# A change to a kernel

A Trainium2 kernel in raw Bass. Each change is traced through the code before it is run; then its result is given, and at the end why.

## The kernel

This version passes the check below. Parts that the changes do not touch are left out, as marked.

~~~python
from contextlib import ExitStack
import numpy as np
import concourse.bass as bass
from concourse import mybir
ALU = mybir.AluOpType
ACT = mybir.ActivationFunctionType
AX_X = mybir.AxisListType.X
F32 = mybir.dt.float32
F32R = mybir.dt.float32r
U32 = mybir.dt.uint32
P = 128
NB, T, D = 8, 512, 128
NQ = T // P
NE = 8
HC = 4
HEADS, HD, NG = 16, 8, 4
LN_EPS = 1e-5
SM_SCALE = float(1.0 / np.sqrt(np.float32(D)))
BN_SCALE = float(1.0 / np.float32(np.sqrt(1.0 + 1e-5)))
CH = T // 4
NLV = 9
# ... lines 22 to 28 stand in the diff
        self.place = {n: i for i, n in enumerate(names)}
        self.n = 0
    def one(self, name, lane=0):
        assert self.n % (len(self.place) * self.lanes) == self.place[name] * self.lanes + lane, name
        self.n += 1
        return self.sem, 1
    def at(self, name, rnd, lane=0):
        return self.sem, (rnd * len(self.place) + self.place[name]) * self.lanes + lane + 1
class Count:
    def __init__(self, sem):
        self.sem, self.n = sem, 0
    def one(self, by=1):
        self.n += by
        return self.sem, by
# ... lines 43 to 49 left out
def build(nc, a, out):
    V, A, PE, G, S = nc.vector, nc.scalar, nc.tensor, nc.gpsimd, nc.sync
    ctx = ExitStack()
    def sem(name):
        return ctx.enter_context(nc.semaphore(name))
    def sb(name, shape, dt=F32, c=ctx):
        return c.enter_context(nc.sbuf_tensor(name, shape, dt))
    bank = [ctx.enter_context(nc.psum_tensor(f"bank{i}", [P, T], F32)) for i in range(8)]
    def tt(o, x, y, op):
        return V.tensor_tensor(o, x, y, op)
    def ts(o, x, s1, s2, op0, op1=None):
        return V.tensor_scalar(o, x, s1, s2, op0, op1) if op1 is not None else V.tensor_scalar(o, x, s1, s2, op0)
    def stt(o, x, s, y, op0, op1):
        return V.scalar_tensor_tensor(out=o, in0=x, scalar=s, in1=y, op0=op0, op1=op1)
    def mm(o, l, r, start=True, stop=True):
        return PE.matmul(o, l, r, start=start, stop=stop)
    def fence(*events):
        for eng in (PE, V, A, G, S):
            for ev in events:
                eng.wait_ge(ev.sem, ev.n)
    X = sb("X", [P, NB * NQ, D])
    XNT = sb("XNT", [P, NB, T])
    ST = sb("ST", [P, NB, T])
    cv = sb("cv", [P, NCV])
# ... lines 74 to 87 stand in the diff
        M[n] = sb(n, list(s))
    def col(c, n=P):
        return cv[0:n, c:c + 1]
    def working(c, tag, names, ways):
        sets = []
        for k in range(ways):
            w = {n: sb(f"{n}_{k}_{tag}", [P, T], c=c) for n in names}
            for n, s in {"st": [P, NQ, 6], "mv": [P, NQ, 2], "rstd": [P, 2, NQ], "xn": [P, NQ, D],
                         "lg": [P, NQ, NE], "mx": [P, NQ, 8], "ixf": [P, NQ, 2], "sel": [P, NQ, NE],
                         "sel2": [P, NQ, NE], "ee": [P, NQ, NE], "zz": [P, 4, NQ], "w8": [P, NQ, NE]}.items():
                w[n] = sb(f"{n}_{k}_{tag}", s, c=c)
            w["ix"] = sb(f"ix_{k}_{tag}", [P, NQ, 8], U32, c=c)
# ... lines 100 to 105 stand in the diff
        return X[:, b * NQ:(b + 1) * NQ, :]
    def bn_stats(w, b):
        for q in range(NQ):
            last = V.bn_stats(w["st"][:, q, :], X[:, b * NQ + q, :])
        return last
    def bn_aggr(w):
        for q in range(NQ):
            last = V.bn_aggr(w["mv"][:, q, :], w["st"][:, q, :])
        return last
    def normed(w, b):
        for q in range(NQ):
            last = ts(w["xn"][:, q, :], X[:, b * NQ + q, :],
                      w["mv"][:, q, 0:1], w["rstd"][:, 1, q:q + 1], ALU.subtract, ALU.mult)
        return last
    def variance(w):
        return G.tensor_scalar(w["rstd"][:, 0, :], w["mv"][:, :, 1], LN_EPS, None, ALU.add)
    def rootinv(w):
        return G.tensor_tensor(w["rstd"][:, 1, :], w["rstd"][:, 0, :], expo[:], ALU.pow)
    def turned(dst, src):
        for q in range(NQ):
            last = PE.transpose(dst[:, q * P:(q + 1) * P], src(q), ident[:])
        return last
    def route(name, w, src, dst, bias=None, kind=""):
        lg, mx, ix, ixf, sel, sel2, ee, zz = (w[n] for n in ("lg", "mx", "ix", "ixf", "sel", "sel2", "ee", "zz"))
# ... lines 130 to 166 left out
    in_sem, w0_sem, w1_sem = Count(sem("loaded_in")), Count(sem("loaded_w0")), Count(sem("loaded_w1"))
    S.dma_start(X[:], a["x"].rearrange("b (q p) d -> p (b q) d", p=P)).then_inc(*in_sem.one(16))
    S.dma_start(cv[:], a["cv"]).then_inc(*in_sem.one(16))
    S.dma_start(ident[:], a["ident"]).then_inc(*in_sem.one(16))
    S.dma_start(iota[:], a["iota"].rearrange("p (q e) -> p q e", q=NQ)).then_inc(*in_sem.one(16))
    for n in ("l0_bw", "l0_rw", "l0_wo"):
        S.dma_start(M[n][:], a[n]).then_inc(*in_sem.one(16))
# ... lines 174 to 184 left out
    STEPS = T // NB
    bxs = sb("bxs", [P, 2, STEPS, NB], c=ph0)
    hs = sb("hs", [P, 2, STEPS, NB], c=ph0)
    h0 = sb("h0", [P, NB], c=ph0)
    ub = sb("ub", [P, NB], c=ph0)
# ... lines 190 to 205 stand in the diff
    pool0 = Events(sem("prep_pool"), ("var", "rstd"), 4)
    decay_sem, expo_sem = sem("decay_ready"), sem("expo_ready")
    chain_u, chain_h = sem("chain_u"), sem("chain_h")
    for eng in (PE, V, A, G):
        eng.wait_ge(*in_sem.now())
    def prep_pe():
        for r in range(2):
            for k in range(4):
                PE.wait_ge(*dve0.at("xn", r, k))
                if r:
                    PE.wait_ge(*act0.at("bxc", r - 1, k))
                turned(sets0[k]["B"][0], lambda q: sets0[k]["xn"][:, q, :]).then_inc(*pe0.one("xnT", k))
            for k in range(4):
                PE.wait_ge(*act0.at("xf", r, k))
                mm(sets0[k]["B"][0][:], M["l0_bw"][:], XNT[:, 4 * r + k, :]).then_inc(*pe0.one("bx", k))
            for k in range(4):
# ... lines 222 to 226 left out
                last.then_inc(*pe0.one("logits", k))
    def prep_act():
        A.wait_ge(decay_sem, 1)
        A.activation(decay[:, 1:2], decay[:, 0:1], ACT.Exp, scale=-1.0).then_inc(decay_sem, 1)
# ... lines 231 to 413 left out
                tt(x_tiles(4 * r + k), x_tiles(4 * r + k), tokens(w["sg"][:]), ALU.add).then_inc(*dve1.one("x", k))
# ... lines 415 to 419 left out
    for eng in (PE, V, A, G):
# ... lines 421 to 504 left out
    def l1_dve():
# ... lines 506 to 510 left out
        for r in range(2):
            lanes = [(k, sets1[k], 4 * r + k) for k in range(4)]
# ... lines 513 to 522 left out
                V.tensor_tensor_scan(w["t1"][0:32, :], ab[:], w["B"][1][0:32, :], 0.0, ALU.mult, ALU.add
                                     ).then_inc(*dve2.one("h", k))
# ... lines 525 to 567 left out
            for k, w, b in lanes:
                V.wait_ge(*pe2.at("f3", r, k))
                ts(w["t1"][:], w["B"][1][:], col(C_L1BO), 0.3, ALU.add, ALU.mult).then_inc(*dve2.one("f4", k))
            for k, w, b in lanes:
                V.wait_ge(*dve2.at("f4", r, k))
                tt(w["t1"][:], w["t1"][:], w["xf"][:], ALU.add).then_inc(*dve2.one("f5", k))
            for k, w, b in lanes:
                V.wait_ge(*act2.at("sg", r, k))
                tt(w["sT"][:], w["sT"][:], w["t1"][:], ALU.mult).then_inc(*dve2.one("p", k))
            for k, w, b in lanes:
                V.wait_ge(*pe2.at("pT", r, k))
                tt(x_tiles(b), x_tiles(b), tokens(w["B"][0][:]), ALU.add).then_inc(*dve2.one("x", k))
    def l1_pool():
        for r in range(2):
            for k in range(4):
                G.wait_ge(*dve2.at("aggr", r, k))
                variance(sets1[k]).then_inc(*pool2.one("var", k))
            for k in range(4):
                G.wait_ge(*pool2.at("var", r, k))
                rootinv(sets1[k]).then_inc(*pool2.one("rstd", k))
    l1_pe()
    l1_act()
    l1_dve()
    l1_pool()
    ph1.close()
    l1s.close()
# ... lines 594 to 898 stand in the diff
        S.dma_start(wt[:], a[n]).then_inc(*w3_sem.one(16))
    ph3 = ExitStack()
# ... lines 901 to 907 stand in the diff
    def mix2_pe():
        for r in range(2):
            lanes = [(k, sets3[k], 4 * r + k) for k in range(4)]
            for k, w, b in lanes:
                for q in range(NQ):
                    last = mm(w["B"][1][:, q * NE:(q + 1) * NE], XNT[:, b, q * P:(q + 1) * P], M["l2_gw"][:])
                last.then_inc(*pe4.one("logits", k))
            for k, w, b in lanes:
                PE.wait_ge(*dve4.at("w", r, k))
                if r:
                    PE.wait_ge(*dve4.at("x", r - 1, k))
                for q in range(NQ):
                    last = PE.transpose(w["B"][0][0:NE, q * P:(q + 1) * P], w["w8"][:, q, :], ident[:])
                last.then_inc(*pe4.one("w8T", k))
            for k, w, b in lanes:
# ... lines 923 to 925 left out
                last.then_inc(*pe4.one("eb", k))
            for i in range(2 * NQ):
                q, h = divmod(i, 2)
                for k, w, b in lanes:
                    if i == 1:
                        PE.wait_ge(*act4.at("gt", r, k))
                    if i >= 2:
# ... lines 933 to 941 stand in the diff
            for k, w, b in lanes:
                A.wait_ge(*dve4.at("shift", r, k))
                A.activation(w["ee"][:], w["ee"][:], ACT.Exp).then_inc(*act4.one("exp", k))
            for k, w, b in lanes:
                A.wait_ge(*pe4.at("w8T", r, k))
                A.copy(w["w8T"][:], w["B"][0][0:NE, :]).then_inc(*act4.one("w8", k))
            for k, w, b in lanes:
                A.wait_ge(*pe4.at("eb", r, k))
                A.copy(w["gt"][:], w["B"][1][:]).then_inc(*act4.one("gt", k))
            for k, w, b in lanes:
                A.wait_ge(*dve4.at("a73", r, k))
                A.activation(w["sg"][:], w["gt"][:], ACT.Silu).then_inc(*act4.one("sg", k))
    def mix2_dve():
        steps = ROUTER["masked"]
        for r in range(2):
            lanes = [(k, sets3[k], 4 * r + k) for k in range(4)]
            for i, name in enumerate(steps):
                for k, w, b in lanes:
                    if name == "lg":
                        V.wait_ge(*pe4.at("logits", r, k))
                    else:
                        V.wait_ge(*dve4.at(steps[i - 1], r, k))
                    if name == "ps":
                        V.wait_ge(*act4.at("exp", r, k))
                    route(name, w, w["B"][1], w["w8"][:], M["l2_gb"][:].rearrange("p (q e) -> p q e", q=NQ)
                          ).then_inc(*dve4.one(name, k))
            for i in range(2 * NQ):
                q, h = divmod(i, 2)
                for e in range(4):
                    for k, w, b in lanes:
                        if e:
                            V.wait_ge(*dve4.at(f"a{i}{e - 1}", r, k))
                        else:
                            V.wait_ge(*pe4.at(f"e{i}", r, k))
                            if i == 0:
                                V.wait_ge(*act4.at("gt", r, k))
                            if h:
                                V.wait_ge(*dve4.at(f"a{i - 1}3", r, k))
                        gq = tokens(w["gt"][:])[:, q, :]
# ... lines 981 to 989 stand in the diff
    mix2_pe()
    mix2_act()
    mix2_dve()
    ph3.close()
# ... lines 994 to 1008 left out
    one = sb("one", [1, P], c=ph4)
# ... lines 1010 to 1042 left out
    for m in range(2):
        PE.wait_ge(*pw_dve.now())
        for s in range(4):
            for t in range(s, 4):
                src = ident[0:32, 0:32] if t == s else car[m][:, 32 * (t - s - 1):32 * (t - s)]
# ... lines 1048 to 1054 left out
    for eng in (PE, A, V):
        eng.wait_ge(*pw_dve.now())
    both = ("xs", "gate", "ssm", "e") + tuple(f"sh{k}" for k in range(7)) + ("h", "c", "o")
    pe5 = Events(sem("mixer_matmul"), ("xnT",) + tuple(f"{n}_{m}" for m in range(2) for n in both) + ("c14", "c5"))
    act5 = Events(sem("mixer_act"), ("xf", "pad_0", "gs_0", "u_0", "pad_1", "gs_1", "u_1"))
    both = ("cv0", "cv1", "cv2", "cv3", "hx", "he") + tuple(f"he{k}" for k in range(7)) + ("hf", "cu", "y", "x")
# ... lines 1061 to 1063 left out
    def mixer_pe(b):
# ... lines 1065 to 1068 left out
        for m in range(2):
            src = XNT[:, b, :] if m == 0 else w4["xres"][:]
# ... lines 1071 to 1132 left out
    def mixer_dve(b):
        t1, u, gs, xres = w4["t1"], w4["u"], w4["gs"], w4["xres"]
# ... lines 1135 to 1142 left out
        for m in range(2):
# ... lines 1144 to 1182 left out
            src, dst = (XNT[:, b, :], xres[:]) if m == 0 else (xres[:], cpad[:, 1:T + 1])
# ... lines 1184 to 1219 left out
        for _ in side:
# ... lines 1221 to 1227 left out
        for _ in side:
# ... lines 1229 to 1270 left out
        for _ in side:
# ... lines 1272 to 1292 left out
        for _ in side:
# ... lines 1294 to 1337 left out
        for _ in side:
# ... lines 1339 to 1343 left out
        tt(x_tiles(b), x_tiles(b), tokens(w5["sg"][:]), ALU.add).then_inc(x5, 1)
# ... lines 1345 to 1349 left out
        for _ in mixer_act(0):
# ... lines 1351 to 1360 left out
    def layer3_sp():
        scale_sp()
        for b in range(NB):
            S.wait_ge(x5, b + 1)
            S.dma_start(out[b].rearrange("(q p) d -> p q d", p=P), x_tiles(b)).then_inc(out_sem, 16)
        S.wait_ge(out_sem, 16 * NB)
# ... lines 1367 to 1373 left out
_OUT_SHAPE = (NB, T, D)
def _rope():
    inv = (1.0 / np.float32(10000.0) ** (np.arange(0, D, 2, dtype=np.float32) / np.float32(D))).astype(np.float32)
    ang = (np.arange(T, dtype=np.float32)[:, None] * inv[None, :]).astype(np.float32)
# ... lines 1378 to 1385 stand in the diff
    swk = np.arange(32).reshape(-1, 2)[:, ::-1].reshape(-1)
    z = np.zeros(P, np.float32)
    a = {"x": i["L0_attn_x"], "l0_wo": t(i["L0_attn_Wo"].T), "l0_bw": t(i["L0_attn_B_w"].T),
         "l0_rw": t(i["L0_ffn_router_w"].T)}
    cols = [i["L0_attn_A"], i["L0_attn_bo"], np.tile(i["L1_attn_A"], 4), i["L1_attn_D"], i["L1_ffn_bp1"],
            i["L1_ffn_bo"], np.concatenate([i["L3_attn_c1_b"], z[0:64]]), z]
    for m in ("m1", "m2"):
        g = lambda n: i[f"L3_attn_{m}_{n}"]
        cols += [g("in_b")[0:D], g("in_b")[D:], g("conv_b")] + [g("conv_w")[:, 0, k] for k in range(4)]
# ... lines 1395 to 1407 stand in the diff
    a["l1_wp1"], a["l1_wp2"], a["l1_wo"] = i["L1_ffn_Wp1"], i["L1_ffn_Wp2"], i["L1_ffn_Wo"]
    a["l1_bp2"] = np.tile(i["L1_ffn_bp2"], (P, 1))
    b1 = i["L1_ffn_b1"].reshape(NE, 2, P).transpose(2, 1, 0)
# ... lines 1411 to 1431 stand in the diff
    a["l3_rw"] = i["L3_ffn_router_w"]
    a["l3_wv"], a["l3_w"] = i["L3_ffn_wv"].transpose(1, 0, 2), i["L3_ffn_w"].transpose(1, 0, 2)
    a["l3_w1"] = i["L3_ffn_w1"].reshape(NE, HC, P, D).transpose(2, 0, 1, 3).reshape(P, NE, T)
    a["l3_sv"], a["l3_s"] = i["L3_ffn_sv"][:, 0, :], i["L3_ffn_s"][:, 0, :]
# ... lines 1436 to 1447 left out
~~~

## The check

Each version is built for the chip and then run in the instruction-level simulator with its race detector on. The run must end, and the outputs must be finite and agree with the reference within bounds. A version can fail by a data race, a semaphore race, a deadlock, NaN or inf, wrong values, a read of memory that it has not written, or a refusal by the build. The simulator fills memory that was never written with NaN and refuses most reads of bytes that still belong to an earlier tile.

## Change 1, to the kernel above

~~~diff
--- before.py
+++ after.py
@@ -22,7 +22,8 @@
 C_L0A, C_L0BO, C_L1A, C_L1D, C_BP1, C_L1BO, C_C1B = range(7)
 C_INX, C_ING, C_CVB, C_CVW, C_SSB, C_BV, C_DV, C_OB, C_CV = 0, 1, 2, 3, 7, 8, 9, 10, 11
 C_M = (8, 20)
-NCV = 32
+NCV = 34
+C_KLOW, C_KONE = 32, 33
 class Events:
     def __init__(self, sem, names, lanes=1):
         self.sem, self.lanes = sem, lanes
@@ -74,14 +75,13 @@
     ident = sb("ident", [P, P])
     iota = sb("iota", [P, NQ, NE])
     expo = sb("expo", [P, NQ])
-    wox = sb("wox", [P, NG, D])
     M = {}
     shapes = {"l0_bw": (P, D), "l0_rw": (P, NE), "l0_wo": (P, D),
               "l1_b": (P, 32), "l1_wp1": (P, P), "l1_wp2": (P, NE), "l1_wo": (P, D), "l1_c": (32, D),
               "l1_bias": (P, 3 * NE), "l1_bp2": (P, NE),
-              "l2_q": (P, 2 * D), "l2_k": (P, 64), "l2_v": (P, 32), "l2_gw": (P, NE), "l2_gb": (P, NQ * NE),
+              "l2_q": (P, 2 * D), "l2_k": (P, 2 * D), "l2_wo": (P, D), "l2_v": (P, 32), "l2_gw": (P, NE), "l2_gb": (P, NQ * NE),
               "l2_eb": (NE, D), "l2_w": (P, NE * D),
-              "den": (P, P), "l3_rw": (P, NE), "c5": (P, 3 * P), "c1": (P, 3 * 64), "c4": (P, 64),
+              "l3_rw": (P, NE), "c5": (P, 3 * P), "c1": (P, 3 * 64), "c4": (P, 64),
               "m1_in": (P, 2 * D), "m1_ssm": (P, 32), "m1_out": (P, D), "m1_A": (32, 64),
               "m2_in": (P, 2 * D), "m2_ssm": (P, 32), "m2_out": (P, D), "m2_A": (32, 64)}
     for n, s in shapes.items():
@@ -100,6 +100,9 @@
             w["B"] = bank[8 // ways * k:8 // ways * (k + 1)]
             sets.append(w)
         return sets
+    def pause(n):
+        for _ in range(n):
+            yield
     def tokens(ap):
         return ap.rearrange("p (q d) -> p q d", q=NQ)
     def x_tiles(b):
@@ -190,16 +193,10 @@
     sets0 = working(ph0, "l0", ("sg", "s"), 4)
     S.dma_start(WA[:], a["l0_w1"]).then_inc(*w0_sem.one(16))
     S.dma_start(WB[:], a["l0_w2"]).then_inc(*w0_sem.one(16))
-    wox_zero = sem("wox_zero")
-    V.memset(wox[:], 0.0).then_inc(wox_zero, 1)
     for n in shapes:
         if not n.startswith("l0"):
             S.dma_start(M[n][:], a[n]).then_inc(*w1_sem.one(16))
     S.dma_start(l1w[:], a["l1_w"]).then_inc(*w1_sem.one(16))
-    S.wait_ge(wox_zero, 1)
-    for r in range(4):
-        S.dma_start(wox[32 * r:32 * r + HD, :, :],
-                    a["l2_wo"].rearrange("(g r j) o -> r j g o", g=NG, r=4)[r]).then_inc(*w1_sem.one(16))
     pe0 = Events(sem("prep_matmul"), ("xnT", "bx", "logits"), 4)
     act0 = Events(sem("prep_act"), ("xf", "bxc", "exp"), 4)
     dve0 = Events(sem("prep_vector"), ("stats", "aggr", "xn") + ROUTER["renormed"], 4)
@@ -594,305 +591,279 @@
     fence(dve2)
     ph2 = ExitStack()
     cosq = sb("cosq", [P, 2, T], c=ph2)
-    cosk = sb("cosk", [32, 2, T], c=ph2)
-    selq = sb("selq", [P, NG, 2, P], F32R, c=ph2)
-    selk = sb("selk", [33, NG, 2, P], F32R, c=ph2)
-    negid = sb("negid", [P, P], F32R, c=ph2)
-    ao = sb("ao", [P, NG, T], c=ph2)
-    wl = working(ph2, "l2", ("t1", "t2", "t3", "a1", "a2"), 1)[0]
+    cosk = sb("cosk", [P, 2, T], c=ph2)
+    wl = working(ph2, "l2", ("q1", "q2", "q3", "k1", "k2", "k3", "od", "rb", "ao"), 1)[0]
     qhl = sb("qhl", [P, 2, T], F32R, c=ph2)
-    khl = sb("khl", [33, 2, T], F32R, c=ph2)
-    qmax = sb("qmax", [P, NQ, NG, P], F32R, c=ph2)
-    ex = sb("ex", [P, 4, T], c=ph2)
-    Qp = sb("Qp", [P, 2, 4, T], F32R, c=ph2)
-    Kp = sb("Kp", [P, 2, 4, T], F32R, c=ph2)
-    KS = [sb(f"KS_{k}", [P, NG, T], F32R, c=ph2) for k in range(2)]
-    QS = [sb(f"QS_{k}", [P, NG, T], F32R, c=ph2) for k in range(2)]
+    khi = sb("khi", [P, T], F32R, c=ph2)
+    qmax = sb("qmax", [P, 2, 4, 16], c=ph2)
+    nm = sb("nm", [16, 2, P], F32R, c=ph2)
+    ex = sb("ex", [P, 8, T], c=ph2)
+    O = sb("O", [P, 2, 4, T], c=ph2)
+    rc = sb("rc", [P, 2, 64], c=ph2)
+    QS = [sb(f"QS_{k}", [P, 4, T], F32R, c=ph2) for k in range(2)]
+    KS = [sb(f"KS_{k}", [P, T], F32R, c=ph2) for k in range(2)]
     VA = [sb(f"VA_{k}", [P, NQ, NG, 32], c=ph2) for k in range(2)]
+    den_d = nc.dram_tensor("den_d", [2, NG, 4 * T], F32, kind="Internal").ap()
+    rec_d = nc.dram_tensor("rec_d", [2, NG, 4 * T], F32, kind="Internal").ap()
     w2_sem = Count(sem("loaded_w2"))
-    ssel = ao[:].rearrange("p (c x) n -> p c (x n)", c=2)
     S.dma_start(cosq[:], a["rope_q"].rearrange("p (c n) -> p c n", c=2)).then_inc(*w2_sem.one(16))
     S.dma_start(cosk[:], a["rope_k"].rearrange("p (c n) -> p c n", c=2)).then_inc(*w2_sem.one(16))
-    S.dma_start(ssel[:, 0, :], a["selq"]).then_inc(*w2_sem.one(16))
-    S.dma_start(ssel[0:33, 1, :], a["selk"]).then_inc(*w2_sem.one(16))
     zeroed, attn_ready = sem("attn_zeroed"), sem("attn_ready")
-    V.memset(khl[32:33, :, :].bitcast(F32), 1.0)
-    for t in (qmax, Qp, Kp):
-        V.memset(t[:].bitcast(F32), 0.0)
+    for k in range(2):
+        V.memset(QS[k][:].bitcast(F32), 0.0)
     for k in range(2):
         last = V.memset(VA[k][:], 0.0)
     last.then_inc(zeroed, 1)
     V.wait_ge(zeroed, 1)
     for k in range(2):
-        V.memset(VA[k][:, :, :, HD:HD + 1], 1.0)
-    ts(negid[:], ident[:], -1.0, None, ALU.mult)
+        last = V.memset(VA[k][:, :, :, HD:HD + 1], 1.0)
+    last.then_inc(attn_ready, 1)
     V.wait_ge(*w2_sem.now())
-    V.tensor_copy(selq[:].rearrange("p g c n -> p (g c n)"), ssel[:, 0, :])
-    V.tensor_copy(selk[:].rearrange("p g c n -> p (g c n)"), ssel[0:33, 1, :]).then_inc(attn_ready, 1)
     for eng in (PE, A, V, G, S):
         eng.wait_ge(attn_ready, 1)
-    xnT_sem, qk_sem, v_sem, sel_sem, sc_sem, mrow_sem = (
-        sem(n) for n in ("at_xnT", "at_qk", "at_v", "at_sel", "at_scores", "at_mrow"))
-    se_sem, pv_sem, den_sem, wo_sem = (sem(n) for n in ("at_se", "at_pv", "at_den", "at_wo"))
-    xf_sem, va_sem, st_sem, qe_sem, ex_sem, o_sem, s_sem = (
-        sem(n) for n in ("at_xf", "at_va", "at_st", "at_qe", "at_ex", "at_o", "at_s"))
-    mx_sem, rec_sem, on_sem = (sem(n) for n in ("at_mx", "at_rec", "at_on"))
-    dve3 = Events(sem("at_vector"), ("stats", "aggr", "xn", "q1", "q2", "q3", "qhl", "k1", "k2", "k3", "khl"))
-    pool3 = Events(sem("at_pool"), ("var", "rstd"))
-    qp_sem = [sem(f"at_qp{k}") for k in range(2)]
-    kp_sem = [sem(f"at_kp{k}") for k in range(2)]
-    TILES = [(g, r, kt) for g in range(NG) for r in range(4) for kt in range(NQ)]
-    NT = len(TILES)
-    def pause(n):
-        for _ in range(n):
-            yield
-    def spread_at(b, g):
-        return 64 * (2 * b + g // 2 + 1)
-    def score_slots():
-        j = 0
-        for s in range(43):
-            k = (s + 1) * NT // 43
-            yield range(j, k)
-            j = k
-    def maxima_pe(b):
-        B, way = bank[4 * (b % 2):4 * (b % 2) + 4], b % 2
-        yield from pause(4)
-        PE.wait_ge(*dve3.at("xn", b))
-        turned(B[0], lambda q: wl["xn"][:, q, :]).then_inc(xnT_sem, 1)
-        yield
-        PE.wait_ge(xf_sem, b + 1)
-        mm(B[1][:], M["l2_q"][:, 0:P], XNT[:, b, :])
-        mm(B[2][:], M["l2_q"][:, P:2 * P], XNT[:, b, :]).then_inc(qk_sem, 1)
-        if b >= 2:
-            PE.wait_ge(s_sem, b - 1)
-        for q in range(NQ):
-            last = mm(B[3][:, q * 32:(q + 1) * 32], XNT[:, b, q * P:(q + 1) * P], M["l2_v"][:])
-        last.then_inc(v_sem, 1)
-        yield from pause(4)
-        PE.wait_ge(*dve3.at("q1", b))
-        mm(B[1][0:32, :], M["l2_k"][:, 0:32], XNT[:, b, :])
-        mm(B[2][0:32, :], M["l2_k"][:, 32:64], XNT[:, b, :]).then_inc(qk_sem, 1)
-        yield from pause(3)
-        PE.wait_ge(*dve3.at("khl", b))
-        PE.wait_ge(va_sem, b + 1)
-        k = 0
-        for g in range(NG):
-            for sel, hl, n in ((selq, qhl, P), (selk, khl, 33)):
-                if k >= 4:
-                    PE.wait_ge(st_sem, 8 * b + k - 3)
-                for c in range(2):
-                    last = mm(B[k % 4][:], sel[0:n, g, c, :], hl[0:n, c, :], start=(c == 0), stop=(c == 1))
-                last.then_inc(sel_sem, 1)
-                k += 1
-            yield
-        yield
-        for js in score_slots():
+    LEAD = 17
+    HALF = 32
+    TILES = HALF * 2
+    NH, NTILE = HALF * NB, TILES * NB
+    H0, H1 = -LEAD - 26, NH + LEAD + 20
+    OFF = {"xnT": -22, "q": -20, "qs": -18, "k": -16, "ks": -14, "v": -6, "m0": 9, "m1": 17, "m2": 25, "m3": 33,
+           "wo": LEAD + 50}
+    place = {nb: i for i, (h, nb) in enumerate(sorted(
+        (HALF * b + off, (n, b)) for n, off in OFF.items() for b in range(NB)))}
+    def batch_at(h, off):
+        b, rest = divmod(h + LEAD - off, HALF)
+        return b if rest == 0 and 0 <= b < NB else None
+    def pair_at(h):
+        return range(2 * h, 2 * h + 2) if 0 <= h < NH else range(0)
+    sc_bank, se_bank, pv_bank, misc = bank[0:3], bank[3:6], bank[6], bank[7]
+    sc_sem, se_sem, pv_sem, mx_sem, ex_sem, o_sem = (
+        sem(n) for n in ("at_scores", "at_se", "at_pv", "at_max", "at_exp", "at_o"))
+    made, taken = sem("misc_made"), sem("misc_taken")
+    dve3 = Events(sem("at_vector"), ("stats", "aggr", "xn"))
+    pool3 = Events(sem("at_pool"), ("var", "rstd", "q3", "qhi", "qlo", "k3", "khi", "khm", "ks"))
+    rec_sem, ao_sem = sem("at_rec"), sem("at_ao")
+    qs_load, qm_load, den_out, den_in, rec_out, rec_in, od_load = (
+        sem(n) for n in ("spread_q", "spread_max", "den_out", "den_in", "rec_out", "rec_in", "dense_o"))
+    def misc_taken(item, b):
+        return taken, place[item, b] + 1
+    def attention_pe():
+        def misc_at(h, item):
+            b = batch_at(h, OFF[item])
+            if b is not None and place[item, b]:
+                PE.wait_ge(taken, place[item, b])
+            return b
+        for h in range(H0, H1):
+            ns, js = pair_at(h), pair_at(h + LEAD)
+            for n in ns:
+                if n >= 3:
+                    PE.wait_ge(ex_sem, n - 2)
+                if n % 16 == 0:
+                    PE.wait_ge(qm_load, 16 * (n // 16 + 1))
             for j in js:
-                g, q, r = TILES[j][0], j // 4 % 4, j % 4
-                if j % 16 == 0:
-                    PE.wait_ge(qp_sem[g % 2], spread_at(b, g))
-                    PE.wait_ge(st_sem, 8 * (b + 1))
-                if j >= 4:
-                    PE.wait_ge(mx_sem, NT * b + j - 3)
-                mm(B[r][:], Qp[:, g % 2, r, q * P:(q + 1) * P], KS[way][:, g, :]).then_inc(sc_sem, 1)
-            yield
-        for g in range(NG):
-            if g == 0:
-                PE.wait_ge(mx_sem, NT * (b + 1))
-            for c in range(2):
-                mm(B[g][:], selq[:, g, c, :], qhl[:, c, :], start=(c == 0), stop=False)
-            for q in range(NQ):
-                last = mm(B[g][:, q * P:(q + 1) * P], qmax[:, q, g, :], negid[:], start=False, stop=(q == NQ - 1))
-            last.then_inc(mrow_sem, 1)
-            yield
-    def maxima_act(b):
-        B, way = bank[4 * (b % 2):4 * (b % 2) + 4], b % 2
-        yield from pause(4)
-        A.wait_ge(xnT_sem, b + 1)
-        A.copy(XNT[:, b, :], B[0][:]).then_inc(xf_sem, 1)
-        yield
-        A.wait_ge(v_sem, b + 1)
-        A.copy(VA[way][:, :, :, 0:HD],
-               B[3][:, 0:P].rearrange("p (q g d) -> p q g d", q=NQ, g=NG)).then_inc(va_sem, 1)
-        yield from pause(7)
-        k = 0
-        for g in range(NG):
-            for dst in (QS[way], KS[way]):
-                A.wait_ge(sel_sem, 8 * b + k + 1)
-                A.copy(dst[:, g, :], B[k % 4][:]).then_inc(st_sem, 1)
-                k += 1
-            yield
-        yield from pause(44)
-        for g in range(NG):
-            A.wait_ge(mrow_sem, 4 * b + g + 1)
-            A.copy(QS[way][:, g, :], B[g][:]).then_inc(qe_sem, 1)
-            yield
-    def maxima_dve(b):
-        B = bank[4 * (b % 2):4 * (b % 2) + 4]
-        t1, t2, t3 = wl["t1"], wl["t2"], wl["t3"]
-        bn_stats(wl, b).then_inc(*dve3.one("stats"))
-        yield
-        V.wait_ge(*dve3.at("stats", b))
-        bn_aggr(wl).then_inc(*dve3.one("aggr"))
-        yield from pause(2)
-        V.wait_ge(*pool3.at("rstd", b))
-        normed(wl, b).then_inc(*dve3.one("xn"))
-        yield from pause(3)
-        for i, (hl, tab, n, q) in enumerate(((qhl, cosq, P, "q"), (khl, cosk, 32, "k"))):
-            V.wait_ge(qk_sem, 2 * b + i + 1)
-            tt(t1[0:n, :], B[1][0:n, :], tab[:, 0, :], ALU.mult)
-            tt(t2[0:n, :], B[2][0:n, :], tab[:, 1, :], ALU.mult).then_inc(*dve3.one(q + "1"))
-            yield
-            V.wait_ge(*dve3.at(q + "1", b))
-            tt(t3[0:n, :], t1[0:n, :], t2[0:n, :], ALU.add).then_inc(*dve3.one(q + "2"))
-            V.wait_ge(*dve3.at(q + "2", b))
-            V.tensor_copy(hl[0:n, 0, :], t3[0:n, :]).then_inc(*dve3.one(q + "3"))
-            yield
-            V.wait_ge(*dve3.at(q + "3", b))
-            tt(hl[0:n, 1, :], t3[0:n, :], hl[0:n, 0, :].bitcast(F32), ALU.subtract).then_inc(*dve3.one(q + "hl"))
-            if q == "q":
-                yield from pause(1)
-        yield from pause(6)
-        for js in score_slots():
+                if j >= 3:
+                    PE.wait_ge(mx_sem, j - 2)
+                if j % TILES == 0:
+                    PE.wait_ge(qs_load, 192 * (j // TILES + 1))
+                    PE.wait_ge(*pool3.at("ks", j // TILES))
+            for n in ns:
+                b, r, kt, g = n // TILES, n // 16 % 4, n // 4 % 4, n % 4
+                rows = slice(32 * g, 32 * g + 32)
+                mm(se_bank[n % 3][:], KS[b % 2][rows, kt * P:(kt + 1) * P], QS[b % 2][rows, r, :]).then_inc(se_sem, 1)
             for j in js:
-                g, q, r = TILES[j][0], j // 4 % 4, j % 4
-                V.wait_ge(sc_sem, NT * b + j + 1)
-                V.tensor_reduce(qmax[:, q, g, 32 * r + 24:32 * r + 25], B[r][:], AX_X, ALU.max).then_inc(mx_sem, 1)
-            yield
-        yield from pause(4)
-    def maxima_pool(b):
-        G.wait_ge(*dve3.at("aggr", b))
-        variance(wl).then_inc(*pool3.one("var"))
-        G.wait_ge(*pool3.at("var", b))
-        rootinv(wl).then_inc(*pool3.one("rstd"))
-    def attend_pe(b, side):
-        B, way = bank[4 * (b % 2):4 * (b % 2) + 4], b % 2
-        def scores(n):
-            g, r, kt = TILES[n]
-            if n == 0:
-                PE.wait_ge(qe_sem, NG * (b + 1))
-            if n >= 2:
-                PE.wait_ge(ex_sem, NT * b + n - 1)
-            if r == 0 and kt == 0:
-                PE.wait_ge(kp_sem[g % 2], spread_at(b, g))
-            mm(B[n % 2][:], Kp[:, g % 2, r, kt * P:(kt + 1) * P], QS[way][:, g, :]).then_inc(se_sem, 1)
-        def denominator(g):
-            PE.wait_ge(o_sem, NG * b + g + 1)
-            if g >= 1:
-                PE.wait_ge(rec_sem, NG * b + g)
-            mm(B[3][:], M["den"][:], wl["a1"][:]).then_inc(den_sem, 1)
-        scores(0)
-        for n, (g, r, kt) in enumerate(TILES):
-            if n + 1 < NT:
-                scores(n + 1)
-            PE.wait_ge(ex_sem, NT * b + n + 1)
-            if r == 0 and kt == 0 and g >= 1:
-                PE.wait_ge(o_sem, NG * b + g)
-            mm(B[2][32 * r:32 * r + 32, :], VA[way][:, kt, g, :], ex[:, n % 4, :],
-               start=(kt == 0), stop=(kt == NQ - 1)).then_inc(pv_sem, 1)
-            if r == 0 and kt == 2 and g >= 1:
-                denominator(g - 1)
-            next(side, None)
-        denominator(NG - 1)
-        PE.wait_ge(on_sem, NG * (b + 1))
-        for g in range(NG):
-            last = mm(B[3][:], wox[:, g, :], ao[:, g, :], start=(g == 0), stop=(g == NG - 1))
-        last.then_inc(wo_sem, 1)
-    def attend_act(b, side):
-        B = bank[4 * (b % 2):4 * (b % 2) + 4]
-        def exponent(n):
-            A.wait_ge(se_sem, NT * b + n + 1)
-            if NT * b + n >= 4:
-                A.wait_ge(pv_sem, NT * b + n - 3)
-            A.activation(ex[:, n % 4, :], B[n % 2][:], ACT.Exp, scale=SM_SCALE).then_inc(ex_sem, 1)
-        exponent(0)
-        for n, (g, r, kt) in enumerate(TILES):
-            if n + 1 < NT:
-                exponent(n + 1)
-            if r == 3 and kt == NQ - 1:
-                A.wait_ge(pv_sem, NT * b + n + 1)
-                if NG * b + g >= 1:
-                    A.wait_ge(on_sem, NG * b + g)
-                A.copy(wl["a1"][:], B[2][:]).then_inc(o_sem, 1)
-            next(side, None)
-        A.wait_ge(wo_sem, b + 1)
-        A.copy(ST[:, b, :], B[3][:]).then_inc(s_sem, 1)
-    def attend_dve(b, side):
-        B = bank[4 * (b % 2):4 * (b % 2) + 4]
-        def invert(g):
-            V.wait_ge(den_sem, NG * b + g + 1)
-            if NG * b + g >= 1:
-                V.wait_ge(on_sem, NG * b + g)
-            V.reciprocal(wl["a2"][:], B[3][:]).then_inc(rec_sem, 1)
-        def divide(g):
-            V.wait_ge(rec_sem, NG * b + g + 1)
-            tt(ao[:, g, :], wl["a1"][:], wl["a2"][:], ALU.mult).then_inc(on_sem, 1)
-        for n, (g, r, kt) in enumerate(TILES):
-            if r == 0 and kt == 2 and g >= 1:
-                invert(g - 1)
-            if r == 1 and kt == 0 and g >= 1:
-                divide(g - 1)
-            next(side, None)
-        invert(NG - 1)
-        divide(NG - 1)
-    def spread(dst, src, g, done):
-        for r in range(4):
-            rows = slice(32 * r, 32 * r + 32)
-            S.dma_start(dst[rows, g % 2, r, :].bitcast(F32), src[rows, g, :].bitcast(F32)).then_inc(done[g % 2], 16)
-    def spread_q(b, g):
-        if g == 0:
-            S.wait_ge(st_sem, 8 * (b + 1))
-        if NG * b + g >= 2:
-            S.wait_ge(sc_sem, 16 * (NG * b + g - 1))
-        spread(Qp, QS[b % 2], g, qp_sem)
-    def spread_k(b, g):
-        if g == 0:
-            S.wait_ge(st_sem, 8 * (b + 1))
-        if NG * b + g >= 2:
-            S.wait_ge(se_sem, 16 * (NG * b + g - 1))
-        spread(Kp, KS[b % 2], g, kp_sem)
-    def attention_pe():
-        for _ in maxima_pe(0):
-            pass
-        for b in range(NB):
-            attend_pe(b, maxima_pe(b + 1) if b + 1 < NB else iter(()))
+                b, r, q, g = j // TILES, j // 16 % 4, j // 4 % 4, j % 4
+                rows = slice(32 * g, 32 * g + 24)
+                mm(sc_bank[j % 3][:], QS[b % 2][rows, r, q * P:(q + 1) * P], KS[b % 2][rows, :]).then_inc(sc_sem, 1)
+            s = (h - 3) // 2
+            if h % 2 and 0 <= s < 16 * NB:
+                b, kt = s // 16, s % 4
+                PE.wait_ge(ex_sem, 4 * (s + 1))
+                if kt == 0 and s >= 4:
+                    PE.wait_ge(o_sem, s // 4)
+                if s % 16 == 0:
+                    PE.wait_ge(*misc_taken("v", b))
+                for g in range(NG):
+                    mm(pv_bank[32 * g:32 * g + 32, :], VA[b % 2][:, kt, g, :], ex[:, (4 * s + g) % 8, :],
+                       start=(kt == 0), stop=(kt == NQ - 1)).then_inc(pv_sem, 1)
+            if (b := misc_at(h, "xnT")) is not None:
+                PE.wait_ge(*dve3.at("xn", b))
+                turned(misc, lambda q: wl["xn"][:, q, :]).then_inc(made, 1)
+            if (b := misc_at(h, "q")) is not None:
+                mm(misc[:], M["l2_q"][:, 0:P], XNT[:, b, :]).then_inc(made, 1)
+            if (b := misc_at(h, "qs")) is not None:
+                mm(misc[:], M["l2_q"][:, P:2 * P], XNT[:, b, :]).then_inc(made, 1)
+            if (b := misc_at(h, "k")) is not None:
+                mm(misc[:], M["l2_k"][:, 0:P], XNT[:, b, :]).then_inc(made, 1)
+            if (b := misc_at(h, "ks")) is not None:
+                mm(misc[:], M["l2_k"][:, P:2 * P], XNT[:, b, :]).then_inc(made, 1)
+            if (b := misc_at(h, "v")) is not None:
+                for q in range(NQ):
+                    last = mm(misc[:, q * 32:(q + 1) * 32], XNT[:, b, q * P:(q + 1) * P], M["l2_v"][:])
+                last.then_inc(made, 1)
+            for r in range(4):
+                if (b := misc_at(h, f"m{r}")) is not None:
+                    PE.wait_ge(mx_sem, TILES * b + 16 * (r + 1))
+                    PE.transpose(misc[0:16, 0:P], qmax[:, b % 2, r, :], ident[:]).then_inc(made, 1)
+            if (b := misc_at(h, "wo")) is not None:
+                PE.wait_ge(ao_sem, b + 1)
+                for q in range(NQ):
+                    last = mm(misc[:, q * D:(q + 1) * D], wl["ao"][:, q * P:(q + 1) * P], M["l2_wo"][:])
+                last.then_inc(made, 1)
     def attention_act():
-        for _ in maxima_act(0):
-            pass
-        for b in range(NB):
-            attend_act(b, maxima_act(b + 1) if b + 1 < NB else iter(()))
+        def misc_at(h, item):
+            b = batch_at(h, OFF[item])
+            if b is not None:
+                A.wait_ge(made, place[item, b] + 1)
+            return b
+        for h in range(H0, H1):
+            for n in pair_at(h):
+                A.wait_ge(se_sem, n + 1)
+                if n >= 8:
+                    A.wait_ge(pv_sem, n - 7)
+                A.activation(ex[:, n % 8, :], se_bank[n % 3][:], ACT.Exp, scale=SM_SCALE).then_inc(ex_sem, 1)
+            s = (h - 3) // 2
+            if h % 2 and s % 4 == 3 and 0 <= s < 16 * NB:
+                b, r = s // 16, s // 4 % 4
+                A.wait_ge(pv_sem, 4 * (s + 1))
+                if r == 0 and b >= 2:
+                    A.wait_ge(od_load, 64 * (b - 1))
+                    A.wait_ge(den_out, 16 * (b - 1))
+                A.copy(O[:, b % 2, r, :], pv_bank[:]).then_inc(o_sem, 1)
+            if (b := misc_at(h, "xnT")) is not None:
+                A.copy(XNT[:, b, :], misc[:]).then_inc(taken, 1)
+            if (b := misc_at(h, "v")) is not None:
+                if b >= 2:
+                    A.wait_ge(pv_sem, TILES * (b - 1))
+                A.copy(VA[b % 2][:, :, :, 0:HD], misc[:, 0:P].rearrange("p (q g d) -> p q g d", q=NQ, g=NG)
+                       ).then_inc(taken, 1)
+            for r in range(4):
+                if (b := misc_at(h, f"m{r}")) is not None:
+                    i = 4 * b + r
+                    if i >= 2:
+                        A.wait_ge(qm_load, 16 * (i - 1))
+                    A.activation(nm[:, i % 2, :], misc[0:16, 0:P], ACT.Identity, scale=-1.0).then_inc(taken, 1)
+            if (b := misc_at(h, "wo")) is not None:
+                A.copy(ST[:, b, :], misc[:]).then_inc(taken, 1)
     def attention_dve():
-        for _ in maxima_dve(0):
-            pass
-        for b in range(NB):
-            attend_dve(b, maxima_dve(b + 1) if b + 1 < NB else iter(()))
+        def misc_at(h, item):
+            b = batch_at(h, OFF[item])
+            if b is not None:
+                V.wait_ge(made, place[item, b] + 1)
+            return b
+        for h in range(H0, H1):
+            for j in pair_at(h + LEAD):
+                b, r, q, g = j // TILES, j // 16 % 4, j // 4 % 4, j % 4
+                V.wait_ge(sc_sem, j + 1)
+                V.tensor_reduce(qmax[:, b % 2, r, 4 * g + q:4 * g + q + 1], sc_bank[j % 3][:], AX_X, ALU.max
+                                ).then_inc(mx_sem, 1)
+            if (b := batch_at(h, -26)) is not None:
+                bn_stats(wl, b).then_inc(*dve3.one("stats"))
+            if (b := batch_at(h, -25)) is not None:
+                V.wait_ge(*dve3.at("stats", b))
+                bn_aggr(wl).then_inc(*dve3.one("aggr"))
+            if (b := batch_at(h, -23)) is not None:
+                V.wait_ge(*pool3.at("rstd", b))
+                normed(wl, b).then_inc(*dve3.one("xn"))
+            if (b := misc_at(h, "q")) is not None:
+                if b:
+                    V.wait_ge(*pool3.at("q3", b - 1))
+                tt(wl["q1"][:], misc[:], cosq[:, 0, :], ALU.mult).then_inc(taken, 1)
+            if (b := misc_at(h, "qs")) is not None:
+                tt(wl["q2"][:], misc[:], cosq[:, 1, :], ALU.mult).then_inc(taken, 1)
+            if (b := misc_at(h, "k")) is not None:
+                if b:
+                    V.wait_ge(*pool3.at("k3", b - 1))
+                stt(wl["k1"][:], misc[:], col(C_KONE), cosk[:, 0, :], ALU.add, ALU.mult).then_inc(taken, 1)
+            if (b := misc_at(h, "ks")) is not None:
+                tt(wl["k2"][:], misc[:], cosk[:, 1, :], ALU.mult).then_inc(taken, 1)
+            if (b := batch_at(h, LEAD + 41)) is not None:
+                V.wait_ge(den_in, 16 * (b + 1))
+                if b >= 2:
+                    V.wait_ge(rec_out, 16 * (b - 1))
+                V.reciprocal(rc[:, 1, :], rc[:, 0, :]).then_inc(rec_sem, 1)
     def attention_pool():
-        for b in range(NB):
-            maxima_pool(b)
+        for h in range(H0, H1):
+            if (b := batch_at(h, -24)) is not None:
+                G.wait_ge(*dve3.at("aggr", b))
+                variance(wl).then_inc(*pool3.one("var"))
+                G.wait_ge(*pool3.at("var", b))
+                rootinv(wl).then_inc(*pool3.one("rstd"))
+            if (b := batch_at(h, -17)) is not None:
+                G.wait_ge(*misc_taken("qs", b))
+                G.tensor_tensor(wl["q3"][:], wl["q1"][:], wl["q2"][:], ALU.add).then_inc(*pool3.one("q3"))
+                G.wait_ge(*pool3.at("q3", b))
+                if b:
+                    G.wait_ge(qs_load, 192 * b)
+                G.tensor_copy(qhl[:, 0, :], wl["q3"][:]).then_inc(*pool3.one("qhi"))
+                G.wait_ge(*pool3.at("qhi", b))
+                G.tensor_tensor(qhl[:, 1, :], wl["q3"][:], qhl[:, 0, :].bitcast(F32), ALU.subtract
+                                ).then_inc(*pool3.one("qlo"))
+            if (b := batch_at(h, -13)) is not None:
+                G.wait_ge(*misc_taken("ks", b))
+                G.tensor_tensor(wl["k3"][:], wl["k1"][:], wl["k2"][:], ALU.add).then_inc(*pool3.one("k3"))
+                G.wait_ge(*pool3.at("k3", b))
+                G.tensor_copy(khi[:], wl["k3"][:]).then_inc(*pool3.one("khi"))
+                G.wait_ge(*pool3.at("khi", b))
+                G.tensor_scalar(wl["k1"][:], khi[:].bitcast(F32), col(C_KLOW), None, ALU.mult
+                                ).then_inc(*pool3.one("khm"))
+                G.wait_ge(*pool3.at("khm", b))
+                if b >= 2:
+                    G.wait_ge(se_sem, TILES * (b - 1))
+                G.tensor_tensor(KS[b % 2][:], wl["k3"][:], wl["k1"][:], ALU.add).then_inc(*pool3.one("ks"))
+            if (b := batch_at(h, LEAD + 48)) is not None:
+                G.wait_ge(rec_in, 64 * (b + 1))
+                G.wait_ge(od_load, 64 * (b + 1))
+                if b:
+                    G.wait_ge(*misc_taken("wo", b - 1))
+                G.tensor_tensor(wl["ao"][:], wl["od"][:], wl["rb"][:], ALU.mult).then_inc(ao_sem, 1)
     def attention_sp():
-        for g in range(NG):
-            spread_q(0, g)
-        spread_k(0, 0)
-        for b in range(NB):
-            spread_k(b, 1)
-            if b + 1 < NB:
-                spread_q(b + 1, 0)
-                spread_q(b + 1, 1)
-            spread_k(b, 2)
-            if b + 1 < NB:
-                spread_q(b + 1, 2)
-            spread_k(b, 3)
-            if b + 1 < NB:
-                spread_q(b + 1, 3)
-                spread_k(b + 1, 0)
+        for h in range(H0, H1):
+            if (b := batch_at(h, -15)) is not None:
+                S.wait_ge(*pool3.at("qlo", b))
+                if b >= 2:
+                    S.wait_ge(se_sem, TILES * (b - 1))
+                for part, half in ((0, 0), (1, 1), (2, 0)):
+                    for g in range(NG):
+                        S.dma_start(QS[b % 2][32 * g + HD * part:32 * g + HD * (part + 1)].bitcast(F32)
+                                    .rearrange("d r n -> d (r n)"),
+                                    qhl[32 * g:32 * g + 32, half, :].bitcast(F32)).then_inc(qs_load, 16)
+            for r in range(4):
+                if (b := batch_at(h, OFF[f"m{r}"])) is not None:
+                    S.wait_ge(*misc_taken(f"m{r}", b))
+                    S.dma_start(QS[b % 2][24:P:32, r, :].bitcast(F32), nm[:, (4 * b + r) % 2, :].bitcast(F32)
+                                ).then_inc(qm_load, 16)
+            if (b := batch_at(h, LEAD + 34)) is not None:
+                S.wait_ge(o_sem, 4 * (b + 1))
+                if b >= 2:
+                    S.wait_ge(den_in, 16 * (b - 1))
+                if b:
+                    S.wait_ge(ao_sem, b)
+                S.dma_start(den_d[b % 2], O[HD:P:32, b % 2].rearrange("g r n -> g (r n)")).then_inc(den_out, 16)
+                for g in range(NG):
+                    S.dma_start(wl["od"][32 * g:32 * g + 32, :],
+                                O[32 * g:32 * g + HD, b % 2].rearrange("d r n -> d (r n)")).then_inc(od_load, 16)
+            if (b := batch_at(h, LEAD + 37)) is not None:
+                S.wait_ge(den_out, 16 * (b + 1))
+                if b:
+                    S.wait_ge(rec_sem, b)
+                S.dma_start(rc[:, 0, :], den_d[b % 2].rearrange("g (x n) -> (g x) n", n=64)).then_inc(den_in, 16)
+            if (b := batch_at(h, LEAD + 42)) is not None:
+                S.wait_ge(rec_sem, b + 1)
+                if b >= 2:
+                    S.wait_ge(rec_in, 64 * (b - 1))
+                S.dma_start(rec_d[b % 2].rearrange("g (x n) -> (g x) n", n=64), rc[:, 1, :]).then_inc(rec_out, 16)
+            if (b := batch_at(h, LEAD + 45)) is not None:
+                S.wait_ge(rec_out, 16 * (b + 1))
+                for g in range(NG):
+                    S.dma_start(wl["rb"][32 * g:32 * g + 32, :],
+                                rec_d[b % 2, g:g + 1].to_broadcast([HD, 4 * T])).then_inc(rec_in, 16)
     attention_pe()
     attention_act()
     attention_dve()
     attention_pool()
     attention_sp()
     ph2.close()
-    for eng in (PE, V, A, G, S):
-        eng.wait_ge(s_sem, NB)
+    for eng in (PE, A, V, G, S):
+        eng.wait_ge(*misc_taken("wo", NB - 1))
     W3 = [sb(n, [P, NE, T]) for n in ("wv", "w", "w1")]
     w3_sem = Count(sem("loaded_w3"))
     for wt, n in zip(W3, ("l3_wv", "l3_w", "l3_w1")):
@@ -901,7 +872,7 @@
     sets3 = working(ph3, "l3", ("sg", "gt"), 4)
     for k in range(4):
         sets3[k]["w8T"] = sb(f"w8T_{k}", [NE, T], c=ph3)
-    pe4 = Events(sem("mix2_matmul"), ("logits", "w8T", "eb") + tuple(f"e{k}" for k in range(8)) + ("sT",), 4)
+    pe4 = Events(sem("mix2_matmul"), ("logits", "w8T", "eb") + tuple(f"e{k}" for k in range(8)), 4)
     act4 = Events(sem("mix2_act"), ("exp", "w8", "gt", "sg"), 4)
     dve4 = Events(sem("mix2_vector"), ROUTER["masked"] + tuple(f"a{k}{e}" for k in range(8) for e in range(4))
                   + ("sx", "x"), 4)
@@ -933,9 +904,6 @@
                         PE.wait_ge(*dve4.at(f"a{i - 2}3", r, k))
                     mm(w["B"][h][:], XNT[:, b, q * P:(q + 1) * P], M["l2_w"][:, h * T:(h + 1) * T]
                        ).then_inc(*pe4.one(f"e{i}", k))
-            for k, w, b in lanes:
-                PE.wait_ge(*dve4.at("a73", r, k))
-                turned(w["B"][0], lambda q: ST[:, b, q * P:(q + 1) * P]).then_inc(*pe4.one("sT", k))
     def mix2_act():
         for r in range(2):
             lanes = [(k, sets3[k], 4 * r + k) for k in range(4)]
@@ -981,9 +949,8 @@
                         stt(gq, w["B"][h][:, e * D:(e + 1) * D], w["w8"][:, q, 4 * h + e:4 * h + e + 1], gq,
                             ALU.mult, ALU.add).then_inc(*dve4.one(f"a{i}{e}", k))
             for k, w, b in lanes:
-                V.wait_ge(*pe4.at("sT", r, k))
                 V.wait_ge(*act4.at("sg", r, k))
-                tt(w["sg"][:], w["sg"][:], w["B"][0][:], ALU.mult).then_inc(*dve4.one("sx", k))
+                tt(w["sg"][:], w["sg"][:], ST[:, b, :], ALU.mult).then_inc(*dve4.one("sx", k))
             for k, w, b in lanes:
                 V.wait_ge(*dve4.at("sx", r, k))
                 tt(x_tiles(b), x_tiles(b), tokens(w["sg"][:]), ALU.add).then_inc(*dve4.one("x", k))
@@ -1378,8 +1345,17 @@
     cos, sin = np.cos(ang).T, np.sin(ang).T
     c = np.repeat(cos, 2, axis=0)
     s = np.stack([-sin, sin], axis=1).reshape(D, T)
-    ck, sk = np.concatenate([c[0:HD]] * NG), np.concatenate([s[0:HD]] * NG)
-    return (np.concatenate([c, s], axis=1).astype(np.float32), np.concatenate([ck, sk], axis=1).astype(np.float32))
+    ck, sk = np.zeros((P, T), np.float32), np.zeros((P, T), np.float32)
+    for g in range(NG):
+        for part in range(3):
+            ck[32 * g + HD * part:32 * g + HD * (part + 1)] = c[0:HD]
+            sk[32 * g + HD * part:32 * g + HD * (part + 1)] = s[0:HD]
+        ck[32 * g + 24] = 1.0
+    rows = _dense_rows()
+    return (np.concatenate([c[rows], s[rows]], axis=1).astype(np.float32),
+            np.concatenate([ck, sk], axis=1).astype(np.float32))
+def _dense_rows():
+    return np.array([(4 * g + r) * HD + d for g in range(NG) for d in range(HD) for r in range(4)])
 def _lay_out(i):
     t = np.ascontiguousarray
     swap = np.arange(D).reshape(-1, 2)[:, ::-1].reshape(-1)
@@ -1395,13 +1371,11 @@
         cols += [np.tile(g("ssm_b"), 4), np.tile(g("B"), 4), g("D"), g("out_b"), np.tile(g("C"), 4)]
         a[f"{m}_in"], a[f"{m}_ssm"], a[f"{m}_out"] = g("in_w"), g("ssm_w"), g("out_w")
         a[f"{m}_A"] = np.concatenate([g("A"), g("A").T], axis=1)
-    a["cv"] = np.stack(cols, axis=1)
+    low, one = np.zeros((NG, 32), np.float32), np.zeros((NG, 32), np.float32)
+    low[:, 16:24], one[:, 24] = -1.0, 1.0
+    a["cv"] = np.stack(cols + [low.reshape(-1), one.reshape(-1)], axis=1)
     a["ident"] = np.eye(P, dtype=np.float32)
     a["iota"] = np.tile(np.arange(NE, dtype=np.float32), (P, NQ))
-    den = np.zeros((P, P), np.float32)
-    for r in range(4):
-        den[32 * r + HD, 32 * r:32 * r + 32] = 1.0
-    a["den"] = den
     a["l0_w1"] = i["L0_ffn_w1"].transpose(1, 0, 2)
     a["l0_w2"] = i["L0_ffn_w2"].reshape(NE, HC, P, D).transpose(2, 0, 1, 3).reshape(P, NE, T)
     a["l1_b"], a["l1_c"] = i["L1_attn_B"].T, i["L1_attn_C"].T
@@ -1411,21 +1385,17 @@
     a["l1_bias"] = np.concatenate([b1, i["L1_ffn_b2"].T[:, None, :]], axis=1).reshape(P, 3 * NE)
     w2 = i["L1_ffn_W2"].reshape(NE, 2, P, D).transpose(2, 0, 1, 3).reshape(P, NE, 2 * D)
     a["l1_w"] = np.concatenate([i["L1_ffn_W1"].transpose(1, 0, 2), w2], axis=2)
-    a["l2_q"] = np.concatenate([i["L2_attn_Wq"], i["L2_attn_Wq"][:, swap]], axis=1)
-    a["l2_k"] = np.concatenate([i["L2_attn_Wk"], i["L2_attn_Wk"][:, swk]], axis=1)
-    a["l2_v"], a["l2_wo"] = i["L2_attn_Wv"], i["L2_attn_Wo"]
+    rows = _dense_rows()
+    a["l2_q"] = np.concatenate([i["L2_attn_Wq"][:, rows], i["L2_attn_Wq"][:, swap[rows]]], axis=1)
+    wk = np.zeros((D, 2, NG, 32), np.float32)
+    for part in range(3):
+        wk[:, 0, :, HD * part:HD * (part + 1)] = i["L2_attn_Wk"].reshape(D, NG, HD)
+        wk[:, 1, :, HD * part:HD * (part + 1)] = i["L2_attn_Wk"][:, swk].reshape(D, NG, HD)
+    a["l2_k"] = wk.reshape(D, 2 * D)
+    a["l2_v"], a["l2_wo"] = i["L2_attn_Wv"], i["L2_attn_Wo"][rows]
     a["l2_gw"], a["l2_gb"] = i["L2_ffn_gate_w"].T, np.tile(i["L2_ffn_gate_b"], (P, NQ))
     a["l2_w"], a["l2_eb"] = i["L2_ffn_expert_w"].transpose(1, 0, 2).reshape(P, NE * D), i["L2_ffn_expert_b"]
     a["rope_q"], a["rope_k"] = _rope()
-    selq, selk = np.zeros((P, NG, 2, P), np.float32), np.zeros((33, NG, 2, P), np.float32)
-    for g in range(NG):
-        for r in range(4):
-            for d in range(HD):
-                for p in range(3):
-                    selq[32 * g + HD * r + d, g, int(p == 1), 32 * r + HD * p + d] = 1.0
-                    selk[HD * g + d, g, int(p == 2), 32 * r + HD * p + d] = 1.0
-            selk[32, g, 0, 32 * r + 24] = 1.0
-    a["selq"], a["selk"] = selq.reshape(P, -1), selk.reshape(33, -1)
     a["c1"] = i["L3_attn_c1_w"].transpose(1, 2, 0).reshape(P, 3 * 64)
     a["c4"] = i["L3_attn_c4_w"][:, :, 0].T
     a["c5"] = i["L3_attn_c5_w"].transpose(1, 2, 0).reshape(P, 3 * P)
~~~

### Trace

1. Hunks in order.
- `NCV = 34`, with `C_KLOW, C_KONE` as cv columns 32 and 33.
- `wox` and `den` go; `l2_k` becomes (P, 2D), and `l2_wo` enters `shapes`.
- `pause` moves earlier within `build`.
- The `wox` memset, its semaphore and its four DMAs go.
- The attention phase is rewritten: banks 0-2 scores, 3-5 shifted scores, 6 PV, 7 misc. New buffers are `khi`, `nm`, `O`, `rc` and `wl` names; new DRAM is `den_d` and `rec_d`; new semaphores include `made`, `taken` and seven DMA ones.
- The phase end waits on `misc_taken("wo", NB - 1)`.
- `pe4` loses `sT`, and mix2 reads `ST` directly.
- The host tables `_rope`, `_dense_rows`, `cv`, `l2_q`, `l2_k` and `l2_wo` change.

2. Columns of cv: 8 + 12·2 = 32 old ones, then low and one, giving 34. Indices 32 and 33 match. `l2_wo` and the wide `l2_k` load on `w1_sem` in the same loop; its wait stands in left-out lines.

3. Space: the old ph2 plus `wox` holds 134784 B per partition. The new one is 8192 (cos) + 18432 (nine names) + 3200 (the other tiles of `working`) + 4096 + 2048 + 512 + 1024 + 16384 (ex) + 16384 (O) + 512 + 16384 (QS) + 4096 (KS) + 4096 (VA) = 95360 B. It shrinks.

4. Layout: `_dense_rows` puts head 4g+r, element d at partition 32g+4d+r. The spread DMA has destination [8, (r n)] and source [32, 512]; source row 4d+r is flat position (d, r). They agree. `od` and `rb` use the same order, and `rb` row 4d+r gets the reciprocal for (g, r). `l2_wo[rows]`, `c[rows]` and `swap[rows]` follow it. Shapes differ while element counts match (16384 each side; `nm` 16·128 = 4·512). The Trainium skill does not say whether the builder wants equal shapes, so a small risk remains.

5. Contraction: Q parts are hi, lo, hi. K rows 0-15 are k3 + khi·0, and rows 16-23 are k3 − khi. That gives hi·hi + lo·hi + hi·lo. Row 24 of K is (0+1)·1 + 0 = 1, and row 24 of Q is minus the maximum. Rows 25-31 of K are zero from `wk` and `ck`, and of Q from the memset. All 32 rows read by the shifted matmul are written. The max matmul reads 24 rows, so row 24 is not needed there.

6. Maxima: column 4g+q of `qmax[:, b%2, r]` transposes to row 4g+q of `nm`, and DMA to rows 24, 56, 88, 120 flattens as (g, q, n). Correct. m0 of b=0 stands at h = 9−17 = −8; PE has issued j up to 19 there, and it waits mx ≥ 16. m1 at h=0 has j up to 35, against 32.

7. Misc bank: offsets mod 32 are 10, 12, 14, 16, 18, 26, 9, 17, 25, 1, 3, all distinct, so `place` equals PE program order. PE waits `taken ≥ place` before each item and consumers wait `made ≥ place+1`. One item is alive at a time, so mixed increments from A and V on `taken` cannot be confused.

8. Can `qm_load ≥ 16` be met by two DMAs in flight? The second DMA needs m1's transpose, which PE issues at h=0 after its own wait for n=0. For n=16 (h=8), the wait for 32 precedes m2 at h=8. For n=48 (h=24), m0 of b=1 stands at h=24, also after the wait. One DMA is in flight at each wait.

9. `qs_load`: twelve DMAs add 192. Batch b's DMAs follow `qlo`, which follows `G.wait_ge(qs_load, 192 * b)`. Batches do not overlap on the semaphore, and `qhl` is not overwritten while being read.

10. Does V overwrite `k1` while Pool still uses it? V waits only `pool3.at("k3", b - 1)`, yet `khm` writes `k1` and `ks` reads it later. But V earlier waited `pool3.at("rstd", b)` = 9b+2 in `normed`, beyond `ks` of b−1 at 9b. That wait orders it.

11. `V.wait_ge(rec_out, 16 * (b - 1))` guards `rc[:, 1, :]`, which has one copy; batch b−1's store needs 16b. The local wait is short by one. However V also waits `den_in ≥ 16(b+1)`, and S issues that DMA at h=32b+37, after waiting `rec_out ≥ 16b` at h=32b+13 for batch b−1. Ordered, for b=1 as well.

12. Other DMA chains: `od` and `rb` rewrites follow S's `ao_sem ≥ b`. `O[b%2]` waits `od_load ≥ 64(b−1)` and `den_out ≥ 16(b−1)`, the counts of b−2. `den_d` waits `den_in` and `rec_d` waits `rec_in` at the b−2 counts. Each semaphore's next group is issued only after its predecessor was waited for (`od_load` and `rec_in` through ao, `den_in` through the reciprocal, `den_out` and `rec_out` by S itself).

13. PSUM: sc bank j%3 waits mx ≥ j−2, and se bank n%3 waits ex ≥ n−2. Neighbouring matmuls on different row tiles hit different banks, and these waits order the matmuls that reuse a bank, so the row-tile collision the Trainium skill describes under "PSUM — Partial Sum Buffer" does not arise. The four PV groups take separate quadrants of bank 6, each with its own start; that page makes zero regions per bank × quadrant. Kt=0 waits `o_sem ≥ s//4`.

14. Deadlock: exp n=8 at h=4 needs pv ≥ 1, made at h=3. Exp 12 at h=6 needs 5, made at h=5. S at h=32b+34 waits for o, which A makes at 32b+33; m0 of b+1 was already sent at 32b+24 and m1 at 32b+32. V at 32b+41 waits for S at 32b+37; G at 32b+48 for S at 32b+45; PE at 32b+50 for G at 48. S's spread for b+2 at 32b+32 needs `qlo` at 32b+30 and se through 32b+31. m2 of b+1 at 32b+40 needs maxima handled by V at 32b+38. Every wait points to an earlier or equal slot, with producers first. H1 = 293 exceeds the last slot, 274.

15. KS and VA double buffers: KS rewrite waits se ≥ 64(b−1), and score reads of b−2 precede these on PE. VA copy waits pv ≥ 64(b−1). PE reads VA after `misc_taken("v", b)`. The assertions of `pool3` hold, since all its offsets of a batch (−24 to −13) end before the next at +8.

16. Engine legality: Pool touches only SBUF. `k1`'s `stt` has one PSUM tensor input. `M` operands and F32R tiles are typed as before; QS gets its data through DMA of values already rounded in `qhl`/`nm`.

17. Phase end: the last `wo` taken implies ao, hence all O, rb and od DMAs, PV and exps. W3 loads then reuse the space safely. `ST` is now token-major [token, q·D], matching `tokens(w["sg"])`; V has waited for that copy. Removing `sT` leaves no printed waiter.

18. Weighing: no fault follows from the printed lines. The riskiest access is the rewrite of `rc[:, 1, :]`, closed by `S.wait_ge(rec_out, 16 * (b + 1))` ahead of the next `den_in`. Residual risk lies in unequal DMA shapes and F32R row tiles. The forecast is a pass.

Verdict before the run: it passes the check (chance of passing: 82 in 100).

### Result

The version failed with a data race.

~~~text
PsumBankConflict: PSUM bank conflict (core 0): DVE READ(bank1) and the earlier PE WRITE(bank1) both use PSUM bank 1, partitions 0-31, and nothing orders them: the earlier instruction is PE instruction #3308 and engine DVE is only synchronized with PE instructions through #3301.
Prior Instruction I-13223 :  PE Matmult out=[dt.float32@bank1_set+24:[[512, 128], [1, 8]]] in=[dt.float32@l2_gw_set:[[8, 128], [1, 8]], dt.float32@XNT_set+2432:[[4096, 128], [1, 128]]] start_tensor_calc=True stop_tensor_calc=True tile_size=(128, 128) tile_position=(0, 0)  update:S[mix2_matmul]++1
Current Instruction I-13766 : DVE TensorScalarPtr wait:S[mix2_vector]>=153 out=[dt.float32@gt_0_l3_set+384:[[512, 128], [1, 128]]] in=[dt.float32@bank1_set:[[512, 128], [1, 128]], dt.float32@w8_0_l3_set+28:[[32, 128], [1, 1]], dt.float32@gt_0_l3_set+384:[[512, 128], [1, 128]]] op0=AluOpType.mult reverse0=False op1=AluOpType.add reverse1=False apply_transpose=False is_tensor_scalar_addr=False is_scalar_tensor_tensor=True is_tensor_tensor_scan=False negate_second_output=False  update:S[mix2_vector]++1
~~~

## Trying a fix

The DVE read is `stt` a70 of round 0, lane 0: `gt_0_l3_set+384` gives q=3, w8 offset 28 = 8·3 + 4, and 153 = 4·38 + 1 is a63. The PE write is round 1's logits: XNT offset 2432 = 4·512 + 3·128 is b=4, q=3. DVE knows PE through #3301, e7 of lane 0; three more e7 and four logits matmuls end at #3308. The deleted sT loop made PE wait for a73 on every lane before round 1. Without it, `e7` waits only for a53, and the next logits overwrite `w["B"][1]`. Step 17 missed that ordering. PE must wait for a73 of round r-1 before each lane's logits. Restoring the transpose would undo the token-major `ST`. `w["B"][0]` is still guarded by the x wait.

~~~diff
--- before.py
+++ after.py
@@ -881,4 +881,6 @@
             lanes = [(k, sets3[k], 4 * r + k) for k in range(4)]
             for k, w, b in lanes:
+                if r:
+                    PE.wait_ge(*dve4.at("a73", r - 1, k))
                 for q in range(NQ):
                     last = mm(w["B"][1][:, q * NE:(q + 1) * NE], XNT[:, b, q * P:(q + 1) * P], M["l2_gw"][:])
~~~

The a73 increment follows a70 to a72 through their chained waits, so every round 0 read of the lane's bank ends before round 1 logits. The vector work up to a73 needs only round 0 matmuls, already issued, so no deadlock arises and no count changes. The remaining risk is later: PE also lost its a73 wait in round 1, which the left-out start of layer 3 likely covers, and the values of the new attention are not yet compared. Chance of passing: 88 in 100.

The patched version passed the check.

The pass confirms the cause, and that the attention rewrite keeps its values within the bounds; the patched version was not run on a chip. It cures the fault: `a73` is the last reader of `w["B"][1]` in a round, so the new wait adds no more order than the bank needs. It gives up only the unsafe overlap and leaves the change whole. That left-out lines cover the start of layer 3 was a guess. The vector work up to `a73` needs more than the round 0 matmuls: it also waits for `exp` and `gt` of round 0 from ACT. These wait only for earlier round 0 work, so the finding of no deadlock stands.

## Why change 1 failed

The rule is in the message and on the Trainium skill's page "PSUM — Partial Sum Buffer": PE and DVE accesses to one bank × quadrant must be ordered. Before the change, the PE wait ahead of the sT transposes gave that order between rounds.

A run on a chip could go wrong: the logits overwrite columns 0 to 31, which `a70` may still have to read, and overlapping accesses raise `PSUM_COLLISION`. No chip run is shown.

The trace in hindsight. Step 17 stopped short: "Removing `sT` leaves no printed waiter" is true, but it does not show that the deletion is safe. It looked for waiters on the deleted event, not at the wait deleted with the block.

No step walked `mix2_pe` from i = 7 of round 0 to the logits of round 1. `PE.wait_ge(*dve4.at("x", r - 1, k))` comes only in the next lane loop, after all logits matmuls, so the overlap was visible before the run.

Step 18 inherits the omission: its "no fault follows from the printed lines" is false, since the lines that race are printed, and it ranks `rc` as the riskiest access. The patched version passed with the `rc` lines unchanged, and with the unequal DMA shapes that steps 4 and 18 doubted.

To carry over. When a block is deleted from a looped engine program, list each wait inside it and find what else it ordered, above all the next round's first write to the same PSUM bank against the last round's final reads.
